# A change to a kernel

A Trainium2 kernel in raw Bass. Each change is traced through the code before it is run; then its result is given, and at the end why.

## The inputs

From the reference program:

~~~python
kernel_name = 'mk_xattn_ffn_d1_seqx_r8_fc46c3'
~~~

The reference program's inputs, by name, type and shape:

~~~text
x: float32 [32, 56, 512]
ctx_4096: float32 [32, 1500, 512]
L0_xattn_Wq: float32 [1536, 512]
L0_xattn_Wk: float32 [384, 512]
L0_xattn_Wv: float32 [384, 512]
L0_xattn_Wo: float32 [512, 1536]
L0_ffn_W_gate: float32 [512, 8]
L0_ffn_b_gate: float32 [8]
L0_ffn_W_e: float32 [8, 512, 512]
L0_ffn_b_e: float32 [8, 512]
~~~

## The kernel

This version passes the check below. Parts that the changes do not touch are left out, as marked.

~~~python
from contextlib import ExitStack
import concourse.bass as bass
from concourse import mybir
F32 = mybir.dt.float32
F32R = mybir.dt.float32r
U32 = mybir.dt.uint32
I32 = mybir.dt.int32
ALU = mybir.AluOpType
ACT = mybir.ActivationFunctionType
AX = mybir.AxisListType
P = 128
B, Q, D = 32, 56, 512
S = 1500
H, KV, HD = 16, 4, 96
G = H // KV
E = 8
EPS = 1e-5
SCALE = float(HD) ** -0.5
KT = D // P
ROWS = B * Q
SL = S + Q
GQ = G * Q
KD = KV * HD
HH = H * HD
PIECE = P - HD
KTILES = KD // P
CHUNKS = 3
CS = S // CHUNKS
HALVES_C = 2
KH = KT // HALVES_C
LOADS = CHUNKS * HALVES_C
RAW = 3
VT = 125
VTC = CS // VT
NVT = S // VT
GROUPS = 4
GR = ROWS // GROUPS
RT = 112
GT = GR // RT
MQ = HH // P
MK = MQ + KTILES
NOUT = MK + GT
WQP = HH // KD
OSLOTS, OBANKS = 3, 4
TURN_AFTER = NOUT - 4
HALVES = 2 * KV
HALF = GQ // 2
EDGE = (CHUNKS - 1) * CS
ENDS = (SL - EDGE) // 2
EARLY_PARTS = (CHUNKS - 1) * KV
# ... lines 51 to 53 left out
NU = KV * UNITS
SBANKS = 4
AHEAD = 3
PRING = 4
NPROJ = CHUNKS * KTILES + NVT
NHI = 2 * CHUNKS * KTILES + NVT
OT = ROWS // P
HT = HH // P
WOT = HT // LOADS
CAP = ROWS
# ... lines 64 to 69 stand in the diff
START = 1
TERMS = ((0, 0), (0, 1), (1, 0))
def wait_apart(eng, sem, value, waited):
    eng.wait_ge(sem, value)
    eng.sem_inc(waited, 1)
def f(ap):
    return ap.bitcast(F32)
def load_ctx(sp, stream, io, b, n, first=False):
    if not (first and n < RAW):
        sp.wait_ge(stream["lo"], b * LOADS + n - RAW + 1)
    k = n % HALVES_C * KH
    sp.dma_start(stream["raw"][:, n % RAW], io["ctx"][b, n // HALVES_C, :, k:k + KH, :]).then_inc(stream["loaded"][n % RAW], 16)
def split(pool, stream, b, n, raw, parts):
    wait_apart(pool, stream["loaded"][n % RAW], b * 32 + n // RAW * 16 + 16, stream["waited"])
    hi, lo = parts
    pool.tensor_scalar(hi, raw, 1.0, 0.0, ALU.mult, ALU.add).then_inc(stream["hi"], 1)
    pool.wait_ge(stream["hi"], b * LOADS + n + 1)
    pool.tensor_tensor(lo[:, 0:1], raw[:, 0:1], f(hi[:, 0:1]), ALU.subtract)
    pool.tensor_tensor(lo[:, 1:2], raw[:, 1:2], f(hi[:, 1:2]), ALU.subtract).then_inc(stream["lo"], 1)
def split_ctx(pool, stream, b, n):
    c, k = n // HALVES_C, n % HALVES_C * KH
    split(pool, stream, b, n, stream["raw"][:, n % RAW], [p[:, c, k:k + KH] for p in stream["parts"]])
def load_wo(sp, stream, io, n):
    sp.wait_ge(stream["lo"], B * LOADS + n - RAW + 1)
    raw = stream["raw_full"][:, n % RAW].rearrange("p (t d) -> p t d", d=D)
    sp.dma_start(raw, io["wo"][:, n * WOT:(n + 1) * WOT]).then_inc(stream["loaded"][n % RAW], 16)
def split_wo(pool, stream, n):
    split(pool, stream, B, n, stream["raw_full"][:, n % RAW].rearrange("p (t d) -> p t d", d=D),
          [p[:, n * WOT:(n + 1) * WOT] for p in stream["wo"]])
# ... lines 99 to 107 left out
def spread_inverse(sp, stream, scratch, b, home):
    sp.wait_ge(stream["inverse_stored"], b * 16 + 16)
    sp.dma_start(home[1], scratch["rz"][bass.ds(b, 1)].broadcast_to([HD, H * Q])).then_inc(stream["back_loaded"], 16)
def normalize(pool, stream, b, home):
# ... lines 112 to 114 left out
    pool.tensor_tensor(home[0][:, half:], home[0][:, half:], home[1][:, half:], ALU.mult).then_inc(stream["normalized"], 1)
# ... lines 116 to 119 left out
def load_rows(sp, scratch, t, att, loaded):
    sp.dma_start(att, scratch["att"].rearrange("(k p) r -> p k r", p=P)[:, :, bass.ds(t * P, P)]).then_inc(loaded, 16)
def project(nc, w, stream, io, scratch):
    with ExitStack() as ctx:
        sb = lambda name, shape, dt=F32: ctx.enter_context(nc.sbuf_tensor(name, shape, dt))
        sem = lambda name: ctx.enter_context(nc.semaphore(name))
        w_raw = sb("w_raw", [P, 2, KT, KD])
        wq = [sb(f"wq_{n}", [P, KT, HH], F32R) for n in ("hi", "lo")]
# ... lines 128 to 133 left out
        eps = sb("eps_p", [P, 1])
        ident = sb("ident_p", [P, P])
        xt = [sb(f"xt_{n}", [P, 2, KT, GR], F32R) for n in ("hi", "lo")]
        warm = sb("warm_p", [P, 1])
        out = [sb(f"proj_out_{n}", [P, OSLOTS, GR], F32R) for n in ("hi", "lo")]
        pt = [ctx.enter_context(nc.psum_tensor(f"ps_xt{i}", [P, GR], F32)) for i in range(KT)]
        po = [ctx.enter_context(nc.psum_tensor(f"ps_out{i}", [P, GR], F32)) for i in range(OBANKS)]
        waited = sem("waited_p")
        x_loaded = sem("x_loaded")
        first_loaded = [sem(f"first_rows_loaded{t}") for t in range(GT)]
        w_loaded = [sem(f"w_loaded{i}") for i in range(2)]
        consts = sem("consts_ready")
# ... lines 146 to 159 left out
        with nc.Block() as block:
# ... lines 161 to 290 left out
            def _(pe):
# ... lines 292 to 294 left out
                def turn(g):
                    pe.wait_ge(normed, g * GT + GT)
                    pe.wait_ge(xt_lo, START + g * KT)
                    for k in range(KT):
                        for t in range(GT):
                            mm = pe.transpose(pt[k][:, t * RT:(t + 1) * RT], xn[:, t, k * P:(k + 1) * P], ident[0:RT, 0:RT])
                        mm.then_inc(turned, 1)
                def product(g, n):
                    pe.wait_ge(out_lo, START + bank_free(g, n))
                    last = 3 * KT - 1
                    for j in range(3 * KT):
# ... lines 306 to 308 left out
                        if n < MK:
                            stat = wq[a][:, k, n * P:(n + 1) * P] if n < MQ else w["wk"][a][:, k, (n - MQ) * P:(n - MQ + 1) * P]
                            mm = pe.matmul(po[n % OBANKS][:, :], stat, xt[b][:, g % 2, k, :], start=(j == 0), stop=(j == last))
                        else:
                            t = n - MK
                            mm = pe.matmul(po[n % OBANKS][0:RT, 0:KD], xt[a][:, g % 2, k, t * RT:(t + 1) * RT], w["wv"][b][:, k, :],
                                           start=(j == 0), stop=(j == last))
                    mm.then_inc(out_done, 1)
# ... lines 317 to 336 left out
def value_parts(t):
    first = (CHUNKS - 1) * KTILES
    return (first + max(2 * t - 1, 0), first + 2 * t if 0 < t < READY - 1 else PARTS)
def attend(nc, w, stream, io, scratch):
    with ExitStack() as ctx:
        sb = lambda name, shape, dt=F32: ctx.enter_context(nc.sbuf_tensor(name, shape, dt))
        sem = lambda name: ctx.enter_context(nc.semaphore(name))
        ct = stream["parts"]
        kt = [sb("keys_hi", [HD, KV, SL], F32R), sb("keys_lo", [HD + HALVES, KV, SL], F32R)]
        vt_hi = sb("values_hi", [VT, NVT + 1, KV, HD + 1], F32R)
        vt_lo = sb("values_lo", [VT, NVT + 1, KV, HD], F32R)
        q = [sb("queries_hi", [HD + HALVES, KV * GQ], F32R), sb("queries_lo", [HD, KV * GQ], F32R)]
        pr = sb("probs", [VT, PRING, 2 * GQ])
        prs = [sb(f"probs_{n}", [VT, PRING, 2 * GQ], F32R) for n in ("hi", "lo")]
        mpart = sb("max_parts", [HALF, HALVES, CHUNKS])
        mrow = sb("max_rows", [HALF, P])
        own = sb("own_half", [HALVES, HALVES, HALF])
        ident = sb("ident_a", [HALF, HALF])
# ... lines 355 to 360 stand in the diff
        ctx_lo = stream["lo"]
        qk_loaded, v_loaded = sem("qk_loaded"), sem("v_loaded")
        cleared = sem("ident_cleared")
        consts = sem("consts_ready_a")
        proj_done = sem("proj_done")
# ... lines 366 to 370 left out
        first_loaded = sem("first_rows_loaded")
        o_copied = sem("o_copied")
        stored = stream["stored"]
        normalized, att_stored = stream["normalized"], stream["att_stored"]
        q_d = [s[0:HH].rearrange("(h d) (b q) -> b d h q", d=HD, q=Q) for s in scratch["qk"]]
        k_d = [s[HH:HH + KD].rearrange("(i r) (b q) -> b i r q", r=P, q=Q) for s in scratch["qk"]]
        with nc.Block() as block:
            @block.sync
            def _(sp):
                for s in stored:
                    sp.sem_inc(s, START)
                sp.sem_inc(att_stored, START)
                def load_qk(b):
                    for i in range(2):
                        sp.dma_start(f(q[i][0:HD, :]).rearrange("d (h q) -> d h q", q=Q), q_d[i][b]).then_inc(qk_loaded, 16)
                        rows = k_d[i][b]
                        sp.dma_start(f(kt[i][0:HD, 0:KTILES, S:SL]),
                                     rows[:, 0:HD].rearrange("i r q -> r i q")).then_inc(qk_loaded, 16)
                        for j in range(KTILES):
                            sp.dma_start(f(kt[i][j * PIECE:(j + 1) * PIECE, KTILES, S:SL]),
                                         rows[j, HD:P]).then_inc(qk_loaded, 16)
# ... lines 392 to 394 left out
                def store(b, h):
                    sp.wait_ge(o_copied, START + b * KV + h + 1)
                    c = slice(h * GQ, (h + 1) * GQ)
                    sp.dma_start(scratch["raw_att"][b, :, c], osb[0:HD, h % 2, :]).then_inc(stored[h % 2], 16)
                    sp.dma_start(scratch["z"][bass.ds(b, 1), c], osb[HD:HD + 1, h % 2, :]).then_inc(stored[h % 2], 16)
# ... lines 400 to 409 left out
                sp.wait_ge(consts, 3)
                load_v(0)
                def batch(b, first=False):
                    for n in range(RAW):
                        load_ctx(sp, stream, io, b + 1, n)
                    if not first:
                        bring_back(b - 1)
                    for n in range(RAW, LOADS):
                        load_ctx(sp, stream, io, b + 1, n)
                    for h in range(KV - 1):
                        store(b, h)
                    sp.wait_ge(scores_done, b * NU + NU)
                    load_qk(b + 1)
                    store(b, KV - 1)
                    sp.wait_ge(pv_done, START + b * NU + NU)
                    load_v(b + 1)
                batch(0, first=True)
                with sp.Fori(1, B - 1) as b:
                    batch(b)
# ... lines 429 to 443 stand in the diff
                projections_stored(pool, stream)
                for n, ap in enumerate((f(vt_hi[:, NVT]), f(vt_lo[:, NVT]), mrow[:], ident[:], own[:])):
                    pool.memset(ap, 0.0).then_inc(cleared, 1)
                    pool.wait_ge(cleared, n + 1)
                for n, (ap, value) in enumerate(((kt[1][HD:HD + HALVES], -1.0), (vt_hi[:, 0:NVT, :, HD:HD + 1], 1.0),
                                                 (vt_hi[0:Q, NVT, :, HD:HD + 1], 1.0))):
                    pool.memset(f(ap), value).then_inc(consts, 1)
                    pool.wait_ge(consts, n + 1)
                pool.affine_select(out=ident[:], in_=ident[:], compare_op=ALU.not_equal, fill=1.0, base=0,
                                   pattern=[[-1, HALF]], channel_multiplier=1).then_inc(consts, 1)
                pool.wait_ge(consts, 4)
                pool.affine_select(out=own[:], in_=own[:], compare_op=ALU.not_equal, fill=1.0, base=0,
                                   pattern=[[-1, HALVES], [0, HALF]], channel_multiplier=1).then_inc(consts, 1)
                pool.sem_inc(normalized, START)
                def split_next(b):
                    for n in range(LOADS):
                        if n % HALVES_C == 0:
                            pool.wait_ge(proj_done, (b - 1) * NPROJ + CHUNKS * KTILES + (n // HALVES_C + 1) * VTC)
                        split_ctx(pool, stream, b, n)
                split_next(1)
                with pool.Fori(2, B) as b:
                    normalize(pool, stream, b - 2, home)
# ... lines 466 to 478 stand in the diff
                    act.sem_inc(s, START)
                projections_stored(act, stream)
                def keys(b, c, i):
                    s = slice(c * CS, (c + 1) * CS)
                    n = c * KTILES + i
                    act.wait_ge(proj_done, b * NPROJ + n + 1)
                    act.copy(kt[0][0:HD, i, s], pproj[n % 2][0:HD, 0:CS]).then_inc(proj_hi, 1)
                    act.copy(kt[0][i * PIECE:(i + 1) * PIECE, KTILES, s], pproj[n % 2][HD:P, 0:CS]).then_inc(proj_hi, 1)
                def values(b, t):
                    n = CHUNKS * KTILES + t
                    act.wait_ge(proj_done, b * NPROJ + n + 1)
                    act.copy(vt_hi[:, t, :, 0:HD], pproj[n % 2][0:VT, 0:KD].rearrange("p (h d) -> p h d", d=HD)).then_inc(proj_hi, 1)
                def exp(b, u):
# ... lines 492 to 497 left out
                    if u == 2:
                        act.wait_ge(att_stored, START + b * 16)
# ... lines 500 to 595 left out
            def _(pe):
                pe.sem_inc(pv_done, START)
                def project_keys(b, c, i):
# ... lines 599 to 602 left out
                    for j in range(3 * KT):
                        a, v = TERMS[j % 3]
                        mm = pe.matmul(pproj[n % 2][:, 0:CS], w["wk"][a][:, j // 3, i * P:(i + 1) * P], ct[v][:, c, j // 3, :],
                                       start=(j == 0), stop=(j == 3 * KT - 1))
                    mm.then_inc(proj_done, 1)
                def project_values(b, t, part):
# ... lines 609 to 613 left out
                    for j in range(part * half, part * half + half):
                        a, v = TERMS[j % 3]
                        mm = pe.matmul(pproj[n % 2][0:VT, 0:KD], ct[a][:, t // VTC, j // 3, s], w["wv"][v][:, j // 3, :],
# ... lines 617 to 619 left out
                def max_scores(b, p):
# ... lines 621 to 626 left out
                    for i in range(2):
# ... lines 628 to 631 left out
                        mm = pe.matmul(psc[0:HALF, 2 * (p % 2) + i, 0:s.stop - s.start], q[0][0:HD, h * HALF:(h + 1) * HALF],
# ... lines 633 to 638 left out
                def scores(b, u):
# ... lines 640 to 645 left out
                    for n, t in enumerate(tiles):
# ... lines 647 to 654 left out
                        mm = pe.matmul(o, kt[1][:, h, s], q[0][:, c], start=False, stop=True)
                    mm.then_inc(scores_done, 1)
                def weigh(b, u):
# ... lines 658 to 661 left out
                    if h == 0 and j < UNITS - 1:
                        pe.wait_ge(proj_lo, START + b * NPROJ + CHUNKS * KTILES + 2 * j + 2)
                    if j == 0 and h >= 2:
                        pe.wait_ge(o_copied, START + b * KV + h - 1)
                    tiles = (2 * j, 2 * j + 1) if j < UNITS - 1 else (NVT,)
                    for n, t in enumerate(tiles):
                        c = slice(n * GQ, (n + 1) * GQ)
                        o = pav[0:HD + 1, h % 2, 0:GQ]
                        hi, lo = (x[:, u % PRING, c] for x in prs)
                        pe.matmul(o, vt_hi[:, t, h], hi, start=(t == 0), stop=False)
                        pe.matmul(pav[0:HD, h % 2, 0:GQ], vt_lo[:, t, h], hi, start=False, stop=False)
                        mm = pe.matmul(o, vt_hi[:, t, h], lo, start=False, stop=(t == NVT))
                    mm.then_inc(pv_done, 1)
                with pe.Fori(0, B) as b:
# ... lines 676 to 695 left out
                        weigh(b, u)
def combine(nc, stream, early, io, scratch):
    with ExitStack() as ctx:
# ... lines 699 to 725 stand in the diff
        pt = ctx.enter_context(nc.psum_tensor("ps_t", [P, KT, P], F32))
        pg = ctx.enter_context(nc.psum_tensor("ps_g", [P, E], F32))
        pr = ctx.enter_context(nc.psum_tensor("ps_rank", [P, E], F32))
        loaded = [sem(f"rows_loaded{i}") for i in range(2)]
        x_loaded = [sem(f"x_rows_loaded{i}") for i in range(2)]
        small_loaded, consts = sem("small_loaded"), sem("consts_g")
# ... lines 732 to 736 left out
        logits_ready, top_ready, index_ready = sem("logits_ready"), sem("top_ready"), sem("index_ready")
        index_f_ready, sel_ready, tot_ready = sem("index_f_ready"), sem("sel_ready"), sem("tot_ready")
        turned, xt_done, g_done = sem("turned_g"), sem("xt_ready"), sem("gate_logits")
        ranked, place_ready, each_ready, spot_ready, placed = (sem(n) for n in ("ranked", "place_ready", "each_ready", "spot_ready", "placed"))
        cum_ready, cleared, scattered = early["cum_ready"], sem("ids_cleared"), early["scattered"]
# ... lines 742 to 746 left out
        b_loaded, b_hi, b_lo, b_moved = sem("be_loaded"), sem("be_hi_ready"), sem("be_lo_ready"), early["b_moved"]
        be_raw, be, be_lo = stream["raw_full"][0:E, 2, 0:D], early["be"], stream["raw_full"][32:32 + E, 2, 0:D]
        x_v = io["x"].rearrange("(t r) d -> t r d", r=P)
        with nc.Block() as block:
            @block.sync
            def _(sp):
                def load(t):
                    load_rows(sp, scratch, t, att[t % 2], loaded[t % 2])
                def load_x(t):
                    sp.dma_start(x[:, t % 2], x_v[t]).then_inc(x_loaded[t % 2], 16)
                def load_expert(e):
                    if e >= 2:
                        sp.wait_ge(e_lo, e - 1)
                    sp.dma_start(w_raw[:, e % 2], io["we"][:, e, 0:EARLY_W]).then_inc(e_loaded[e % 2], 16)
                def store_rows(t):
                    sp.wait_ge(x1_done, t + 1)
                    sp.dma_start(scratch["x1"][t], x1[:, t % 2]).then_inc(x1_stored[t % 2], 16)
                    sp.wait_ge(normed, t + 1)
                    sp.dma_start(scratch["xn"][t * P:(t + 1) * P], xn[:]).then_inc(xn_stored, 16)
                load(1)
                load_x(0)
                for s in stream["stored"]:
# ... lines 769 to 777 stand in the diff
                sp.dma_start(scratch["ids"].rearrange("(j p) c -> j (p c)", p=P), zeros[:]).then_inc(cleared, 16)
                for t in range(OT):
                    if t + 2 < OT:
                        if t > 0:
                            sp.wait_ge(a_lo, START + t)
                        if t + 2 == OT - 1:
                            sp.wait_ge(stream["att_stored"], START + B * 16)
                        load(t + 2)
                    if t > 0:
                        store_rows(t - 1)
                    if t == 0:
# ... lines 789 to 796 stand in the diff
                            load_late(sp, early, io, e)
                    if t + 2 < OT:
                        sp.wait_ge(x1_done, t + 1)
                        load_x(t + 2)
                store_rows(OT - 1)
                for s in range(2):
                    sp.wait_ge(x1_stored[s], 16 * OT // 2)
# ... lines 804 to 818 stand in the diff
                normalize(pool, stream, B - 1, home)
                def split_expert(e):
                    raw, (hi, lo) = w_raw[:, e % 2], (p[:, e] for p in early["parts"])
                    wait_apart(pool, e_loaded[e % 2], 16 * (e // 2) + 16, waited_pool)
                    pool.tensor_scalar(hi, raw, 1.0, 0.0, ALU.mult, ALU.add).then_inc(e_hi, 1)
                    pool.wait_ge(e_hi, e + 1)
                    n = EARLY_W // LO_PIECES
                    for i in range(LO_PIECES):
                        c = slice(i * n, (i + 1) * n)
                        op = pool.tensor_tensor(lo[:, c], raw[:, c], f(hi[:, c]), ALU.subtract)
                    op.then_inc(e_lo, 1)
                def scatter(t):
                    pool.wait_ge(placed, t + 1)
# ... lines 832 to 845 stand in the diff
                    act.wait_ge(loaded[t % 2], (t + t % 2) // 2 * 16)
                    act.wait_ge(o_done, START + t - 1)
                    act.copy(ats[0][t % 2], att[t % 2]).then_inc(a_hi, 1)
                def deviation(t):
                    act.wait_ge(aggregated, t + 1)
                    act.activation(std[:], mv[:, 1:2], ACT.Sqrt, bias=eps[:]).then_inc(std_done, 1)
                def turn(t):
                    act.wait_ge(turned, START + t + 1)
                    if t > 0:
                        act.wait_ge(g_done, t)
                    act.copy(xt[:], pt[:]).then_inc(xt_done, 1)
                act.sem_inc(a_hi, 1)
# ... lines 858 to 864 stand in the diff
                        split(t + 2)
                    turn(t)
                act.wait_ge(o_done, START + OT)
# ... lines 868 to 870 left out
            def _(dve):
                for s in (a_lo, logits_ready):
                    dve.sem_inc(s, START)
                def split(t):
                    dve.wait_ge(a_hi, t + 1)
                    dve.tensor_tensor(ats[1][t % 2], att[t % 2], f(ats[0][t % 2]), ALU.subtract).then_inc(a_lo, 1)
                def norm(t):
# ... lines 878 to 882 left out
                    dve.tensor_tensor(x1[:, s], po[s][:], x[:, s], ALU.add).then_inc(x1_done, 1)
                    dve.wait_ge(x1_done, t + 1)
                    dve.bn_stats(stats[:], x1[:, s]).then_inc(stats_done, 1)
# ... lines 886 to 890 left out
                    dve.wait_ge(turned, START + t)
                    if t > 0:
                        dve.wait_ge(xn_stored, 16 * t)
# ... lines 894 to 900 stand in the diff
                    dve.max_index(topi[:], top[:], lg[:]).then_inc(index_ready, 1)
                    dve.wait_ge(index_ready, t + 1)
                    dve.tensor_copy(topf[:], topi[:]).then_inc(index_f_ready, 1)
                    dve.wait_ge(index_f_ready, t + 1)
                    for n in range(2):
                        dve.tensor_scalar(sels[:, t, n, :], iota[:], topf[:, n:n + 1], None, ALU.is_equal).then_inc(sel_ready, 1)
                    dve.wait_ge(sel_ready, 2 * t + 2)
                    dve.tensor_tensor(tot[:], sels[:, t, 0, :], sels[:, t, 1, :], ALU.add).then_inc(tot_ready, 1)
                def put(t):
                    dve.wait_ge(ranked, t + 1)
                    dve.tensor_tensor(place[:], pr[:], base[:], ALU.add).then_inc(place_ready, 1)
                    dve.wait_ge(place_ready, t + 1)
                    dve.tensor_tensor(each[:], sels[:, t], place[:].unsqueeze(1).broadcast_to([P, 2, E]), ALU.mult).then_inc(each_ready, 1)
                    dve.wait_ge(each_ready, t + 1)
# ... lines 915 to 926 stand in the diff
                        split(t + 2)
                    if t > 1:
                        put(t - 2)
# ... lines 930 to 938 left out
            def _(pe):
                for s in (o_done, turned):
                    pe.sem_inc(s, START)
                def turn(t):
# ... lines 943 to 945 left out
                    for k in range(KT):
                        mm = pe.transpose(pt[:, k, :], xn[:, k * P:(k + 1) * P], ident[:])
                    mm.then_inc(turned, 1)
                def logits(t):
# ... lines 950 to 957 stand in the diff
                    pe.wait_ge(cum_ready, START + t)
                    pe.matmul(pr[:], allones[:], cum[:], start=False, stop=True).then_inc(ranked, 1)
                def output(t, parts):
# ... lines 961 to 966 stand in the diff
                            logits(t - 2)
                        if t > 0 and j == (n - 14 if last else n - 6):
                            turn(t - 1)
                        if t > 1 and j == n - 6:
                            rank(t - 2)
# ... lines 972 to 981 stand in the diff
                    output(t, [x[t % 2] for x in ats])
                rank(OT - 2)
                turn(OT - 1)
                logits(OT - 1)
                rank(OT - 1)
def load_late(sp, early, io, e):
    if e >= LATE_RING:
        sp.wait_ge(early["late_lo"], e - LATE_RING + 1)
    sp.dma_start(early["late_raw"][:, e % LATE_RING], io["we"][:, e, EARLY_W:]).then_inc(early["late_loaded"][e % LATE_RING], 16)
# ... lines 991 to 993 left out
def split_late_lo(dve, early, e):
    dve.wait_ge(early["late_hi"], e + 1)
    dve.tensor_tensor(early["late_parts"][1][:, e], early["late_raw"][:, e % LATE_RING], f(early["late_parts"][0][:, e]),
                      ALU.subtract).then_inc(early["late_lo"], 1)
def experts(nc, stream, early, io, scratch, out_d):
    with ExitStack() as ctx:
        sb = lambda name, shape, dt=F32: ctx.enter_context(nc.sbuf_tensor(name, shape, dt))
        sem = lambda name: ctx.enter_context(nc.semaphore(name))
        ident, allones, cum = (early[n] for n in ("ident", "allones", "cum"))
# ... lines 1003 to 1005 left out
        x1_all = [stream["raw_full"][:].rearrange("p n c -> p (n c)")[:, t * D:(t + 1) * D] for t in range(X1_RAW)]
# ... lines 1007 to 1018 left out
        sels, spots, base = (early[n] for n in ("selected", "spots", "bases"))
        past, before = (x1_more[0:1, 2 + i, 0:NT * E].rearrange("p (j e) -> p j e", e=E) for i in range(2))
        expert, begin, row, rows = (x1_more[0:1, 4 + i, 0:NT] for i in range(4))
        expert_i = sb("expert_i", [1, NT], I32)
        id_row, id_rows = sb("id_row", [NT, 1], U32), y[0:NT, 0, 0:P]
        index = sb("index", [P, NT], U32)
        po = [ctx.enter_context(nc.psum_tensor(f"ps_e{i}", [P, D], F32)) for i in range(XRING)]
        pt = [ctx.enter_context(nc.psum_tensor(f"ps_x{i}", [P, KT, P], F32)) for i in range(2)]
        pb = [ctx.enter_context(nc.psum_tensor(f"ps_bias{i}", [P, D], F32)) for i in range(2)]
        ptab = ctx.enter_context(nc.psum_tensor("ps_table", [P, D], F32))
        pcnt, prow, pid = ptab[:, 0:E], ptab[0:NT, 64:65], ptab[:, 128:128 + NT]
        consts = sem("consts_e")
        counted, table, row_turned, row_ready = sem("counted"), sem("table"), sem("row_turned"), sem("row_ready")
# ... lines 1032 to 1042 left out
        with nc.Block() as block:
# ... lines 1044 to 1097 left out
            def _(act):
                def hi(j):
# ... lines 1100 to 1116 left out
            def _(dve):
# ... lines 1118 to 1159 left out
                def lo(j):
# ... lines 1161 to 1165 left out
                for j in range(NT):
# ... lines 1167 to 1173 left out
                    dve.tensor_tensor(y[:, s], po[s][:], bias[:, bass.ds(e, 1), :].rearrange("p e d -> p (e d)"), ALU.add).then_inc(biased, 1)
                for t in range(OT):
# ... lines 1176 to 1178 left out
                    dve.tensor_tensor(x1_all[t], x1_all[t], xg[:, s], ALU.add).then_inc(one_added, 1)
                    dve.wait_ge(one_added, t + 1)
                    dve.tensor_tensor(x1_all[t], x1_all[t], y[:, s], ALU.add).then_inc(added, 1)
            @block.tensor
            def _(pe):
# ... lines 1184 to 1187 left out
                def turn(j):
# ... lines 1189 to 1191 left out
                    for k in range(KT):
                        mm = pe.transpose(pt[j % 2][:, k, :], xg[:, j % XRING, k * P:(k + 1) * P], ident[:])
                    mm.then_inc(turned, 1)
                def product(j, e):
# ... lines 1196 to 1198 left out
                    for i, (k, home, c, d0, d1) in enumerate(PIECES):
                        w = (we_early, we_late)[home]
                        for a, v in TERMS:
                            mm = pe.matmul(po[j % XRING][:, d0:d1], xs[a][:, j % XRING, k, :],
                                           w[v][:, bass.ds(e, 1), c:c + d1 - d0].rearrange("p e d -> p (e d)"),
                                           start=(i == 0 and (a, v) == TERMS[0]), stop=(i == len(PIECES) - 1 and (a, v) == TERMS[-1]))
                    mm.then_inc(e_done, 1)
                pe.wait_ge(early["cum_ready"], START + OT)
                pe.matmul(pcnt, allones[:], cum[:], start=True, stop=True).then_inc(counted, 1)
                pe.wait_ge(early["b_moved"], 16)
                pe.wait_ge(consts, 8)
# ... lines 1210 to 1216 stand in the diff
                pe.transpose(pid, id_rows[:], ident[0:NT, 0:NT]).then_inc(ids_turned, 1)
                pe.wait_ge(table, 12)
# ... lines 1219 to 1227 left out
def build(nc, io, out_d):
    scratch = {
        "qk": [nc.dram_tensor(f"qk_{n}", (HH + KD, ROWS), F32, kind="Internal").ap() for n in ("hi", "lo")],
        "v": [nc.dram_tensor(f"v_{n}", (ROWS, KD), F32, kind="Internal").ap() for n in ("hi", "lo")],
        "att": nc.dram_tensor("att_t", (HH, ROWS), F32, kind="Internal").ap(),
        "raw_att": nc.dram_tensor("att_raw", (B, HD, H * Q), F32, kind="Internal").ap(),
        "z": nc.dram_tensor("row_sums", (B, H * Q), F32, kind="Internal").ap(),
        "rz": nc.dram_tensor("inverse_sums", (B, H * Q), F32, kind="Internal").ap(),
        "x1": nc.dram_tensor("x1_rows", (OT, P, D), F32, kind="Internal").ap(),
        "xn": nc.dram_tensor("xn_rows", (ROWS, D), F32, kind="Internal").ap(),
        "ids": nc.dram_tensor("token_ids", ((E * SLOTS + 1) * P, 1), F32, kind="Internal").ap(),
        "y": nc.dram_tensor("expert_rows", (NT * P, D), F32, kind="Internal").ap(),
    }
    with ExitStack() as ctx:
        parts = ctx.enter_context(nc.sbuf_tensor("parts", [P, 2, HT * D], F32R))
        wo = [parts[:, i].rearrange("p (t d) -> p t d", d=D) for i in range(2)]
        raw = ctx.enter_context(nc.sbuf_tensor("raw", [P, RAW, WOT * D], F32))
        sem = lambda name: ctx.enter_context(nc.semaphore(name))
# ... lines 1246 to 1252 stand in the diff
            "loaded": [sem(f"ctx_loaded{i}") for i in range(RAW)],
            "sums": ctx.enter_context(nc.sbuf_tensor("sums", [H, Q], F32)),
            "inverse": ctx.enter_context(nc.sbuf_tensor("inverse", [H, Q], F32)),
            "attended": ctx.enter_context(nc.sbuf_tensor("attended", [HD + 1, 2, GQ], F32)),
            "stored": [sem(f"attended_stored{i}") for i in range(2)], "back_loaded": sem("back_loaded"),
            "normalized": sem("normalized"), "att_stored": sem("att_stored"),
            "first_hi": sem("first_rows_hi"), "first_lo": sem("first_rows_lo"),
            "proj_stored": [sem(f"proj_stored{i}") for i in range(OSLOTS)],
            "sums_loaded": sem("sums_loaded"), "inverted": sem("sums_inverted"), "inverse_stored": sem("inverse_stored"),
            "hi": sem("ctx_hi_ready"), "lo": sem("ctx_lo_ready"), "waited": sem("ctx_waited"),
        }
        with ExitStack() as inner:
            w = {"wk": wk, "wv": [inner.enter_context(nc.sbuf_tensor(f"wv_{n}", [P, KT, KD], F32R)) for n in ("hi", "lo")]}
            project(nc, w, stream, io, scratch)
            attend(nc, w, stream, io, scratch)
        sb = lambda name, shape, dt=F32: ctx.enter_context(nc.sbuf_tensor(name, shape, dt))
        early = {
            "parts": [sb(f"we_early_{n}", [P, E, EARLY_W], F32R) for n in ("hi", "lo")],
            "late_parts": [parts[:, i].rearrange("p (e c) -> p e c", e=E) for i in range(2)],
            "late_raw": raw[:].rearrange("p n c -> p (n c)").rearrange("p (n c) -> p n c", n=LATE_RING),
            "late_loaded": [sem(f"we_late_loaded{i}") for i in range(LATE_RING)],
            "late_hi": sem("we_late_hi"), "late_lo": sem("we_late_lo"), "e_hi": sem("we_early_hi"), "e_lo": sem("we_early_lo"),
# ... lines 1275 to 1282 stand in the diff
        combine(nc, stream, early, io, scratch)
        experts(nc, stream, early, io, scratch, out_d)
def kernel(x, ctx_4096, L0_xattn_Wq, L0_xattn_Wk, L0_xattn_Wv, L0_xattn_Wo, L0_ffn_W_gate, L0_ffn_b_gate,
# ... lines 1286 to 1295 left out
    arrays = {
        "x": np.asarray(x).reshape(ROWS, D),
        "ctx": np.asarray(ctx_4096).reshape(B, CHUNKS, CS, KT, P).transpose(0, 1, 4, 3, 2),
        "wq": stationary(np.asarray(L0_xattn_Wq)),
        "wk": stationary(wk_tiles),
        "wv": stationary(np.asarray(L0_xattn_Wv)),
        "wo": stationary(np.asarray(L0_xattn_Wo)),
        "wg": np.asarray(L0_ffn_W_gate).reshape(KT, P, E).transpose(1, 0, 2),
        "bg": np.asarray(L0_ffn_b_gate).reshape(1, E),
        "we": np.asarray(L0_ffn_W_e).reshape(E, KT, P, D).transpose(2, 0, 1, 3).reshape(P, E, KT * D),
# ... lines 1306 to 1309 left out
    io = {k: nc.dram_tensor(f"in_{k}", v.shape, F32, kind="ExternalInput").ap() for k, v in arrays.items()}
# ... lines 1311 to 1314 left out
~~~

## The check

Each version is built for the chip and then run in the instruction-level simulator with its race detector on. The run must end, and the outputs must be finite and agree with the reference within bounds. A version can fail by a data race, a semaphore race, a deadlock, NaN or inf, wrong values, a read of memory that it has not written, or a refusal by the build. The simulator fills memory that was never written with NaN and refuses most reads of bytes that still belong to an earlier tile.

## Change 1, to the kernel above

~~~diff
--- before.py
+++ after.py
@@ -64,6 +64,7 @@
 SLOTS = CAP // P
 NT = (2 * ROWS + E * (P - 1)) // P
 EARLY_W, LATE_W = 2 * D + D // 2, D // 2 + D
+EXPERT_AT = (0, 1, 3, 4, 6, 7, 9, 10)
 LATE_RING, LO_PIECES = 4, 4
 XRING, X1_RAW = 3, 6
 PIECES = ((0, 0, 0, 0, D), (1, 0, D, 0, D), (2, 0, 2 * D, 0, D // 2), (2, 1, 0, D // 2, D), (3, 1, D // 2, 0, D))
@@ -355,6 +356,7 @@
         sums, inverse = stream["sums"], stream["inverse"]
         osb = stream["attended"]
         home = [pr[0:HD, n:n + 2, :].rearrange("p n c -> p (n c)") for n in (2, 0)]
+        first = f(w["wv"][0][:]).rearrange("p k c -> p (k c)").rearrange("p (k r) -> p k r", r=P)
         pproj = [ctx.enter_context(nc.psum_tensor(f"ps_proj{i}", [P, 512], F32)) for i in range(2)]
         psc = ctx.enter_context(nc.psum_tensor("ps_scores", [P, SBANKS, 512], F32))
         pav = ctx.enter_context(nc.psum_tensor("ps_attended", [P, 2, 512], F32))
@@ -429,15 +431,14 @@
                 for n in range(RAW):
                     load_wo(sp, stream, io, n)
                 bring_back(B - 2)
+                sp.wait_ge(proj_done, B * NPROJ)
+                sp.wait_ge(att_stored, START + (B - 1) * 16)
+                load_rows(sp, scratch, 0, first, first_loaded)
                 load_wo(sp, stream, io, RAW)
                 store(B - 1, 0)
                 for n in range(RAW + 1, LOADS):
                     load_wo(sp, stream, io, n)
-                store(B - 1, 1)
-                sp.wait_ge(stream["lo"], (B + 1) * LOADS)
-                sp.wait_ge(att_stored, START + (B - 1) * 16)
-                load_rows(sp, scratch, 0, stream["first"], first_loaded)
-                for h in range(2, KV):
+                for h in range(1, KV):
                     store(B - 1, h)
             @block.gpsimd
             def _(pool):
@@ -466,13 +467,17 @@
                     split_next(b)
                 normalize(pool, stream, B - 2, home)
                 pool.wait_ge(proj_done, B * NPROJ)
-                for n in range(LOADS):
+                for n in range(LOADS - 1):
                     split_wo(pool, stream, n)
-                (hi, lo), raw = stream["first_parts"], stream["first"]
-                pool.wait_ge(first_loaded, 16)
-                pool.tensor_scalar(hi, raw, 1.0, 0.0, ALU.mult, ALU.add).then_inc(stream["first_hi"], 1)
-                pool.wait_ge(stream["first_hi"], 1)
-                pool.tensor_tensor(lo, raw, f(hi), ALU.subtract).then_inc(stream["first_lo"], 1)
+                    if n == RAW - 1:
+                        (hi, lo), third = stream["first_parts"], HT // 3
+                        pool.wait_ge(first_loaded, 16)
+                        pool.tensor_scalar(hi, first, 1.0, 0.0, ALU.mult, ALU.add).then_inc(stream["first_hi"], 1)
+                        pool.wait_ge(stream["first_hi"], 1)
+                        for i in range(3):
+                            k = slice(i * third, (i + 1) * third)
+                            op = pool.tensor_tensor(lo[:, k], first[:, k], f(hi[:, k]), ALU.subtract)
+                        op.then_inc(stream["first_lo"], 1)
             @block.scalar
             def _(act):
                 for s in (exp_done, o_copied):
@@ -699,27 +704,28 @@
         sb = lambda name, shape, dt=F32: ctx.enter_context(nc.sbuf_tensor(name, shape, dt))
         sem = lambda name: ctx.enter_context(nc.semaphore(name))
         wg = sb("w_gate", [P, KT, E])
-        bg = sb("b_gate", [1, E])
+        bg = sb("b_gate", [P, E])
         ident, allones = early["ident"], early["allones"]
-        upper = sb("upper", [P, P])
+        upper = sb("upper", [P, P], F32R)
         zeros = sb("zeros", [SLOTS * E + 1, P])
         counts = [sb(f"iota_{n}", [P, c], I32) for n, c in (("experts", E), ("bases", E), ("tokens", OT))]
         iota, base = sb("iota_f", [P, E]), early["bases"]
         ids, pos, cum = early["ids"], early["pos"], early["cum"]
         eps = sb("eps_g", [P, 1])
         wo = stream["wo"]
-        att = [stream["first"], sb("att", [P, HT, P])[:]]
+        att = [stream["rows"], sb("att", [P, HT, P])[:]]
         ats = [[home, sb(f"att_{n}", [P, HT, P], F32R)[:]] for home, n in zip(stream["first_parts"], ("hi", "lo"))]
         home = [sb(f"last_{n}", [HD, H * Q])[:] for n in ("attended", "inverse")]
         x = sb("x_rows", [P, 2, D])
         x1 = sb("x1", [P, 2, D])
+        upper_f = x1[:, 1, 0:P]
         stats, mv, std, rstd = sb("stats_g", [P, 6]), sb("mv_g", [P, 2]), sb("std_g", [P, 1]), sb("rstd_g", [P, 1])
         xn = sb("xn_g", [P, D])
         xt = sb("xt_g", [P, KT, P])
         lg = sb("logits", [P, E])
         top, topi = sb("top", [P, E]), sb("top_index", [P, E], U32)
         topf = sb("top_index_f", [P, E])
-        sels, tot = early["selected"], sb("selected_sum", [P, E])
+        sels, tot = early["selected"], sb("selected_sum", [P, E], F32R)
         place, each, spots = sb("place", [P, E]), sb("place_of_each", [P, 2, E]), early["spots"]
         w_raw = sb("we_raw", [P, 2, EARLY_W])
         po = [ctx.enter_context(nc.psum_tensor(f"ps_o{i}", [P, D], F32)) for i in range(2)]
@@ -769,9 +775,10 @@
                     sp.wait_ge(s, START + B * 64)
                 load_back(sp, stream, scratch, B - 1, home)
                 sp.dma_start(wg[:], io["wg"]).then_inc(small_loaded, 16)
-                sp.dma_start(bg[:], io["bg"]).then_inc(small_loaded, 16)
+                sp.dma_start(bg[:], io["bg"].broadcast_to([P, E])).then_inc(small_loaded, 16)
+                load_x(1)
+                sp.wait_ge(stream["lo"], (B + 1) * LOADS)
                 sp.dma_start(be_raw, io["be"]).then_inc(b_loaded, 16)
-                load_x(1)
                 store_inverse(sp, stream, scratch, B - 1)
                 spread_inverse(sp, stream, scratch, B - 1, home)
                 sp.wait_ge(consts, 9)
@@ -789,8 +796,8 @@
                         store_att(sp, stream, scratch, B - 1, home)
                         sp.wait_ge(b_lo, 1)
                         sp.dma_start(f(be[E:2 * E, :]), be_lo).then_inc(b_moved, 16)
-                    if t < E:
-                        load_expert(t)
+                    if t in EXPERT_AT:
+                        load_expert(EXPERT_AT.index(t))
                     if t == OT - 1:
                         sp.wait_ge(a_lo, START + OT - 2)
                         for e in range(LATE_RING):
@@ -804,15 +811,18 @@
                 sp.wait_ge(xn_stored, 16 * OT)
             @block.gpsimd
             def _(pool):
-                for ap, value in ((eps, EPS), (ident, 0.0), (allones, 1.0), (upper, 0.0), (zeros, 0.0), (cum, 0.0)):
-                    pool.memset(ap[:], value).then_inc(consts, 1)
+                for ap, value in ((eps, EPS), (ident, 0.0), (allones, 1.0), (upper_f, 0.0), (zeros, 0.0), (cum, 0.0)):
+                    pool.memset(ap[:].bitcast(F32), value).then_inc(consts, 1)
                 for ap, step, each_row in zip(counts, (1, CAP, P), (0, 0, 1)):
                     pool.iota(ap[:], pattern=[[step, ap.shape[1]]], base=0, channel_multiplier=each_row).then_inc(consts, 1)
+                split_wo(pool, stream, LOADS - 1)
                 pool.wait_ge(consts, 9)
                 pool.affine_select(out=ident[:], in_=ident[:], compare_op=ALU.not_equal, fill=1.0, base=0,
                                    pattern=[[-1, P]], channel_multiplier=1).then_inc(consts, 1)
-                pool.affine_select(out=upper[:], in_=upper[:], compare_op=ALU.is_ge, fill=1.0, base=0,
+                pool.affine_select(out=upper_f, in_=upper_f, compare_op=ALU.is_ge, fill=1.0, base=0,
                                    pattern=[[-1, P]], channel_multiplier=1).then_inc(consts, 1)
+                pool.wait_ge(consts, 11)
+                pool.tensor_copy(upper[:], upper_f).then_inc(consts, 1)
                 for dst, src in zip((iota, base, ids), counts):
                     pool.tensor_copy(dst[:], src[:]).then_inc(consts, 1)
                 pool.sem_inc(cum_ready, START)
@@ -832,14 +842,12 @@
                     for n in range(2):
                         pool.indirect_dma_start(out=scratch["ids"], out_offset=bass.IndirectOffsetOnAxis(pos[:, t, n:n + 1], 0),
                                                 in_=ids[:, t:t + 1], in_offset=None).then_inc(scattered, 16)
-                for e in range(2):
-                    split_expert(e)
                 pool.wait_ge(cleared, 16)
-                pool.wait_ge(consts, 14)
+                pool.wait_ge(consts, 15)
                 for t in range(OT):
                     scatter(t)
-                    if t + 2 < E:
-                        split_expert(t + 2)
+                    if t in EXPERT_AT:
+                        split_expert(EXPERT_AT.index(t))
             @block.scalar
             def _(act):
                 def split(t):
@@ -858,7 +866,7 @@
                 split(1)
                 act.wait_ge(b_loaded, 16)
                 act.copy(be[0:E, :], be_raw).then_inc(b_hi, 1)
-                act.wait_ge(consts, 14)
+                act.wait_ge(consts, 15)
                 for t in range(OT):
                     deviation(t)
                     if t + 2 < OT:
@@ -894,7 +902,7 @@
                     dve.tensor_scalar(xn[:], x1[:, s], mv[:, 0:1], rstd[:], ALU.subtract, ALU.mult).then_inc(normed, 1)
                 def gate(t):
                     dve.wait_ge(g_done, t + 1)
-                    dve.tensor_copy(lg[:], pg[:]).then_inc(logits_ready, 1)
+                    dve.tensor_tensor(lg[:], pg[:], bg[:], ALU.add).then_inc(logits_ready, 1)
                     wait_apart(dve, logits_ready, START + t + 1, waited)
                     dve.max(top[:], lg[:]).then_inc(top_ready, 1)
                     wait_apart(dve, top_ready, t + 1, waited)
@@ -915,12 +923,13 @@
                     dve.tensor_reduce(spots[:, t, :].unsqueeze(2), each[:], AX.X, ALU.add).then_inc(spot_ready, 1)
                     dve.wait_ge(spot_ready, t + 1)
                     dve.tensor_copy(pos[:, t, :], spots[:, t, :]).then_inc(placed, 1)
-                    dve.tensor_tensor(cum[:], cum[:], tot[:], ALU.add).then_inc(cum_ready, 1)
+                    dve.tensor_tensor(cum[:], f(cum[:]), f(tot[:]), ALU.add).then_inc(cum_ready, 1)
                 invert_sums(dve, stream, B - 1)
                 split(1)
                 dve.wait_ge(b_hi, 1)
                 dve.tensor_tensor(be_lo.bitcast(F32R), be_raw, f(be[0:E, :]), ALU.subtract).then_inc(b_lo, 1)
-                dve.wait_ge(consts, 14)
+                dve.wait_ge(consts, 15)
+                dve.wait_ge(small_loaded, 32)
                 for t in range(OT - 1):
                     norm(t)
                     if t + 2 < OT:
@@ -950,8 +959,8 @@
                     pe.wait_ge(xt_done, t + 1)
                     pe.wait_ge(logits_ready, START + t)
                     for k in range(KT):
-                        pe.matmul(pg[:], xt[:, k, :], wg[:, k, :], start=(k == 0), stop=False)
-                    pe.matmul(pg[:], allones[0:1, :], bg[:], start=False, stop=True).then_inc(g_done, 1)
+                        mm = pe.matmul(pg[:], xt[:, k, :], wg[:, k, :], start=(k == 0), stop=(k == KT - 1))
+                    mm.then_inc(g_done, 1)
                 def rank(t):
                     pe.wait_ge(tot_ready, t + 1)
                     pe.matmul(pr[:], upper[:], tot[:], start=True, stop=False)
@@ -961,6 +970,8 @@
                     n = 3 * HT
                     last = t == OT - 1
                     for j in range(n):
+                        if t == 0 and j % (3 * WOT) == 0:
+                            pe.wait_ge(stream["lo"], B * LOADS + j // (3 * WOT) + 1)
                         mm = pe.matmul(po[t % 2][:], parts[TERMS[j % 3][0]][:, j // 3, :], wo[TERMS[j % 3][1]][:, j // 3, :],
                                        start=(j == 0), stop=(j == n - 1))
                         if t > 1 and j == n // 4:
@@ -972,10 +983,9 @@
                             if last:
                                 logits(t - 1)
                     mm.then_inc(o_done, 1)
-                pe.wait_ge(stream["lo"], (B + 1) * LOADS)
                 pe.wait_ge(stream["first_lo"], 1)
                 output(0, stream["first_parts"])
-                pe.wait_ge(consts, 14)
+                pe.wait_ge(consts, 15)
                 pe.wait_ge(small_loaded, 32)
                 for t in range(1, OT):
                     pe.wait_ge(a_lo, START + t)
@@ -1210,7 +1220,7 @@
                 for n in range(E - 2):
                     spread_bias(n)
                 pe.wait_ge(table, 11)
-                pe.matmul(prow, rows[:], allones[0:1, 0:1], start=True, stop=True).then_inc(row_turned, 1)
+                pe.matmul(prow, rows[:], f(allones[0:1, 0:1]), start=True, stop=True).then_inc(row_turned, 1)
                 for n in range(E - 2, E):
                     spread_bias(n)
                 pe.wait_ge(ids_loaded, 16)
@@ -1246,7 +1256,7 @@
         wk = [ctx.enter_context(nc.sbuf_tensor(f"wk_{n}", [P, KT, KD], F32R)) for n in ("hi", "lo")]
         wk_flat = [x[:].rearrange("p k c -> p (k c)") for x in wk]
         stream = {
-            "raw_full": raw, "first": raw[:].rearrange("p n c -> p (n c)")[:, 0:HH].rearrange("p (k r) -> p k r", r=P),
+            "raw_full": raw, "rows": raw[:].rearrange("p n c -> p (n c)")[:, 0:HH].rearrange("p (k r) -> p k r", r=P),
             "first_parts": [x.rearrange("p (k r) -> p k r", r=P) for x in wk_flat],
             "raw": raw[:, :, 0:KH * CS].rearrange("p n (k s) -> p n k s", s=CS), "wo": wo,
             "parts": [parts[:, i, 0:CHUNKS * KT * CS].rearrange("p (c k s) -> p c k s", c=CHUNKS, k=KT) for i in range(2)],
@@ -1275,8 +1285,8 @@
             "xs": [x.rearrange("p (s k r) -> p s k r", s=XRING, k=KT) for x in wk_flat],
             "pick": wk_flat[0][0:2 * E, 0:E * P].rearrange("p (e r) -> p e r", r=P),
             "be": sb("be", [2 * E, D], F32R), "b_moved": sem("be_moved"),
-            "ident": sb("ident_g", [P, P]), "allones": sb("all_ones", [P, P]),
-            "ids": sb("token_ids_f", [P, OT]), "pos": sb("places", [P, OT, 2], U32), "cum": sb("cumulated", [P, E]),
+            "ident": sb("ident_g", [P, P]), "allones": sb("all_ones", [P, P], F32R),
+            "ids": sb("token_ids_f", [P, OT]), "pos": sb("places", [P, OT, 2], U32), "cum": sb("cumulated", [P, E], F32R),
             "selected": sb("selected", [P, OT, 2, E]), "spots": sb("spots", [P, OT, 2]), "bases": sb("bases", [P, E]),
             "cum_ready": sem("cum_ready"), "scattered": sem("ids_scattered"),
         }
~~~

### Trace

1. The diff, in order:
- `EXPERT_AT` is a new tuple of eight tile indices.
- attend: `first` is a view of `wv[0]`, and row tile 0 now loads into it, before `load_wo(RAW)`, after waits on `proj_done` and `att_stored`.
- attend Pool: `split_wo` runs 0..4, with the row-tile split after n=2, its subtraction in three pieces.
- combine buffers: `bg` becomes [P,E]; `upper`, `tot`, `allones` and `cum` become F32R; `upper_f` lies in `x1[:,1]`; `att[0]` is `stream["rows"]`.
- combine sync: `bg` is broadcast, `load_x(1)` moves up, the bias load waits for `lo`, and experts load at `EXPERT_AT`.
- combine Pool: `split_wo(LOADS-1)`, an added copy, and rescheduled expert splits. `consts` waits become 15.
- DVE adds the bias; PE drops the bias matmul and waits on `lo` piecewise in `output(0)`.
- experts: `f(allones[0:1,0:1])`.

2. Shapes. HT = 1536/128 = 12, LOADS = 6, WOT = 2, OT = 14. `wv[0]` holds 4*384 = 1536 elements per partition, exactly 12*128 for `first`. `raw` holds 3*1024 = 3072 elements; `rows` covers 0..1535, so slot 0 and half of slot 1. Slot 2 is outside it. SBUF does not grow noticeably: a [1,E] tensor already reserves its bytes on all partitions.

3. Can the DMA into `first` overwrite `wv[0]` while PE reads it? `sp.wait_ge(proj_done, B * NPROJ)` with NPROJ = 9+12 = 21 gives 672. Each projection group increments at its last matmul, so 672 covers every reader of `wv`. `wk`, the home of `first_parts`, is covered by Pool's own wait for the same value.

4. Could that wait close a cycle? Sync now stands on 672 before `store(B-1,0)`. Values of batch 31 are needed by head 0: `weigh` waits for `proj_lo` when `h == 0`. In `weigh`, PE waits on `o_copied` only for `h >= 2`, and the `osb` slots for heads 0 and 1 depend on stores of batch 30, which are already issued. Projection therefore ends without `store(31,0)`. The wait `att_stored` START+31*16 needs the store of batch 30's attention. `exp` at `u == 2` needs the same value, and every store of batch 31 depends on it, so it must come from `bring_back(B-2)` and Pool's `normalize(B-2)`, both ahead. The body of `bring_back` is left out. No cycle shows.

5. Pool in attend: n=0,1,2, then `first_loaded` 16. Sync issues `load_rows` before `load_wo(3)`, which waits only for lo >= 193, met by split 0. Then `load_wo(4)` needs 194 and, after `store(31,0)`, `load_wo(5)` needs 195. Pool finishes n=3 and 4. The three pieces use slices 0:4, 4:8, 8:12, and the last increments `first_lo`. Pool is strict FIFO by the Trainium skill's PSUM page; its core skew does not matter to slices of the same partitions, and the increment fires on completion over all cores for the last piece, each core having finished its earlier pieces.

6. Piece 5 in combine. Pool waits `loaded[2]` for 32*32+1*16+16 = 1056. Slot 2 received 32*2 context loads (1024) plus pieces 2 and 5 (32), total 1056. `hi` is awaited at 198 and `lo` reaches 198. Sync waits for (B+1)*6 = 198 before overwriting slot 2 with `be_raw`, and `load(2)` into `rows` comes after the same wait. Slots 0 and 1 were last read by splits 3 and 4. This closes.

7. PE in `output(0)`: 36 matmuls, a wait at j = 0,6,...,30 for lo 193..198. At j=6, `j//3` = 2, the first tile of piece 1, wanted lo = 194. At j=30 the tile is 10 and the value 198. Each wait precedes its reads. `first_lo` is awaited before them all. `loaded[0]` in combine first counts tile 2: (2+0)//2*16 = 16.

8. `consts`: six memsets, three iotas (9), two selects (11), the upper copy (12), three copies (15). All printed waits move to 15. The upper copy waits for 11. Is `x1[:,1]` overwritten under `upper_f`? DVE waits for 15 before `norm(0)`; slot 1 is first written at `norm(1)`. Closed.

9. F32R operands. `upper` comes from a copy into F32R; `tot` and `cum` are written by DVE as F32R; `allones` and initial `cum` by bitcast memset of 1.0 and 0.0, as with `vt_hi`. Both matmuls of `rank` pair F32R with F32R, and so does `pcnt`. The `prow` matmul uses plain `rows`, hence the `f(...)` on its partner. Entries are 0, 1 or small counts (cum at most 14 per partition), which any reduced mantissa holds exactly; sums accumulate in fp32. Values stay right.

10. Bias. `io["bg"]` is (1,E), broadcast to [P,E] as a source, which may repeat. `small_loaded` has two DMAs of 16 and DVE now waits for the full 32 before the loop. `pg` in PSUM with `bg` in SBUF gives one PSUM input. The `pg` group has start at k=0 and stop at k=3, and `g_done` sits on the last matmul. The sum is unchanged except in rounding.

11. Does the expert schedule deadlock? Sync loads e0 at t=0, e1 at 1, e2 at 3. e2 needs e_lo >= 1, so Pool's `scatter(0)` and split 0, so `put(0)`, at DVE trip 2. That trip needs output(2), x tile 2 (loaded at sync t=0), xn_stored 32 (`store_rows(1)`, sync t=2) and `split(4)` (load(4), sync t=2). All are issued before sync reaches `load_expert(2)` at t=3. Middle: e4 at t=6 needs split 2 after `scatter(3)`, `put(3)` at trip 5, whose `split(7)` uses load(7) of sync t=5. Last: e7 at t=10 needs e5, split after `scatter(7)`, `put(7)` at trip 9, `split(11)` from load(11) at t=9. Pool counts match: `e_loaded` wants 16*(e//2)+16, and each `w_raw` slot is reused only after its `e_lo`. All eight are split by t=10 of 13.

12. Does sync's wait for 198 block Pool? Piece 5 needs only the load already issued in attend. `normalize(B-1)` comes later in Pool, after sync has moved on to `store_inverse` and `spread_inverse`. `load_x(1)` moved ahead of the wait and its slot is fresh.

13. Space of `wv` is reused after attend. Pool's reads of `first` precede splits 3 and 4, and the block ends before combine begins, the boundary by which all of attend's tensors are released; the Trainium skill does not say how blocks end. No new outstanding DMA touches inner memory: only `load_wo(5)`, into the outer `raw`.

14. Weighing: the riskiest new access is the DMA of row tile 0 over `wv[0]`, closed by `sp.wait_ge(proj_done, B * NPROJ)`. Second is the sparser expert ring, which keeps a margin of one trip. The hidden lines could hold an unadjusted use of `allones` or `cum`, but nothing printed points there. The forecast is a pass.

Verdict before the run: it passes the check (chance of passing: 80 in 100).

### Result

The version passed the check. It also gave the right result on a Trainium2 chip.

## Why change 1 passed

A near version failed with a data race:

~~~text
RaceCondition: Single-core race (core 0)
WRITE(raw) without proper synchronization with prior op READ(raw) which is Pool instruction #685, but this WRITE is only synchronized with Pool instructions through #675. The current op is SDMA packets on HWDGE queue of SP (qSPDynamicHW) engines 0,1,2,3,4,5,6,7 (#1165 on engine 0).
[cut]
~~~

From that version to this one:

~~~diff
--- before.py
+++ after.py
@@ -777,6 +777,7 @@
                 sp.dma_start(wg[:], io["wg"]).then_inc(small_loaded, 16)
                 sp.dma_start(bg[:], io["bg"].broadcast_to([P, E])).then_inc(small_loaded, 16)
+                load_x(1)
+                sp.wait_ge(stream["lo"], (B + 1) * LOADS)
                 sp.dma_start(be_raw, io["be"]).then_inc(b_loaded, 16)
-                load_x(1)
                 store_inverse(sp, stream, scratch, B - 1)
                 spread_inverse(sp, stream, scratch, B - 1, home)
~~~

The easiest place to break is slot 2 of `raw`. The change moves `split_wo(pool, stream, LOADS - 1)` into combine, so Pool still reads piece 5 from that slot there. The DMA engines also write `be_raw`, which is `stream["raw_full"][0:E, 2, 0:D]`, partitions 0 to 7 of the same slot.

The line that orders them is `sp.wait_ge(stream["lo"], (B + 1) * LOADS)`. It asks for 33 * 6 = 198, which only the last subtraction of piece 5 posts. Sync issues the bias load after it, and `load(2)` into slots 0 and 1 later still.

The near version has no such wait before `sp.dma_start(be_raw, io["be"])`. Its message reports a write to `raw` from the SP queue on engines 0 to 7, against a read by Pool #685 while only #675 was covered. The message does not name the lines, but the write fits only `be_raw`: by the DMA page an eight-partition copy on HWDGE uses the eight lowest engines, and every other printed SP load into `raw` spans 128 partitions. The read is then part of the piece 5 split: sync's wait for 195 before `load_wo(5)` already covers piece 2, and piece 5 is the only later Pool read of slot 2.

In the kernel before the change, attend's sync waited for the same 198 before loading row tile 0, so every later load was behind it. The deciding rule, that a write needs proper synchronization with a prior read, comes from the message. Moving `load_x(1)` touches only `x`.

The trace in hindsight. The forecast was right. Step 6 decided it: it found that piece 5 is split in combine and that sync waits for 198 before `be_raw` lands in slot 2. Its 1056 and 198 recount correctly.

Step 5 is false in "`load_wo(4)` needs 194 and, after `store(31,0)`, `load_wo(5)`": the code puts `store(B - 1, 0)` between `load_wo(3)` and `load_wo(4)`. The values 193, 194 and 195 are right. Step 8 is false in "All printed waits move to 15": only the waits for 14 do, while those of sync and Pool for 9 stay and Pool gains one for 11. Its count of 15 is right.

Step 14 put the riskiest access at `wv[0]` and did not list slot 2, which the near run shows to be fragile. Step 4 rested on the left-out body of `bring_back`, and step 13 on how blocks end; the pass leaves no deadlock or race there in the simulator.

To carry over. When the last reader of a shared staging buffer is moved into a later phase, find every later DMA that reuses any slot of it. Check that the issuing queue waits for that reader's final increment, or is otherwise ordered after that read, especially where the old wait was removed with an earlier block.
